# A change to a kernel

A Trainium2 kernel in raw Bass. Each change is traced through the code before it is run; then its result is given, and at the end why.

## The inputs

From the reference program:

~~~python
kernel_name = 'mk_flamingo_gated_d4_seqx_r4_f0add8'
~~~

The reference program's inputs, by name, type and shape:

~~~text
x: float32 [8, 256, 256]
ctx_768: float32 [8, 77, 192]
mask_BxS_bf1: bool [8, 256]
mask_BxS2_bf1: bool [8, 77]
g_xattn: float32 [4]
g_ffn: float32 [4]
L0_xattn_Wq: float32 [256, 128]
L0_xattn_Wk: float32 [192, 128]
L0_xattn_Wv: float32 [192, 256]
L0_xattn_W_film_in: float32 [256, 512]
L0_xattn_b_film_in: float32 [512]
L0_xattn_W_film_out: float32 [256, 512]
L0_xattn_b_film_out: float32 [512]
L0_xattn_g_norm_in: float32 [256]
L0_xattn_b_norm_in: float32 [256]
L0_xattn_g_norm_out: float32 [256]
L0_xattn_b_norm_out: float32 [256]
L0_xattn_g_ffn: float32 [256]
L0_xattn_b_ffn: float32 [256]
L0_xattn_W1: float32 [256, 1024]
L0_xattn_b1: float32 [1024]
L0_xattn_W2: float32 [1024, 256]
L0_xattn_b2: float32 [256]
L0_xattn_log_dt: float32 [256]
L0_xattn_A_re: float32 [256, 64]
L0_xattn_A_im: float32 [256, 64]
L0_xattn_C_re: float32 [256, 64]
L0_xattn_C_im: float32 [256, 64]
L0_xattn_D_skip: float32 [256]
L0_xattn_mod_gate: float32 []
L0_ffn_w_router: float32 [256, 8]
L0_ffn_w1: float32 [8, 256, 1024]
L0_ffn_b1: float32 [8, 1024]
L0_ffn_w2: float32 [8, 1024, 256]
L0_ffn_b2: float32 [8, 256]
L1_xattn_w_q: float32 [256, 1024]
L1_xattn_w_k: float32 [192, 1024]
L1_xattn_w_v: float32 [192, 1024]
L1_xattn_w_out: float32 [1024, 256]
L1_xattn_b_out: float32 [256]
L1_ffn_W1: float32 [8, 256, 1024]
L1_ffn_b1: float32 [8, 1024]
L1_ffn_W2: float32 [8, 1024, 256]
L1_ffn_b2: float32 [8, 256]
L1_ffn_Wr: float32 [256, 8]
L1_ffn_br: float32 [8]
L2_xattn_Wq: float32 [256, 1024]
L2_xattn_Wk: float32 [192, 1024]
L2_xattn_Wv: float32 [192, 1024]
L2_xattn_Wout: float32 [1024, 256]
L2_xattn_bout: float32 [256]
L2_ffn_router_w: float32 [8, 256]
L2_ffn_gate_w: float32 [8, 704, 256]
L2_ffn_up_w: float32 [8, 704, 256]
L2_ffn_down_w: float32 [8, 256, 704]
L3_xattn_Wq: float32 [256, 512]
L3_xattn_Wk: float32 [192, 512]
L3_xattn_Wv: float32 [192, 512]
L3_xattn_Wo: float32 [512, 256]
L3_xattn_bo: float32 [256]
L3_ffn_Wg: float32 [16, 256]
L3_ffn_We_gate: float32 [16, 128, 256]
L3_ffn_We_up: float32 [16, 128, 256]
L3_ffn_We_down: float32 [16, 256, 128]
L3_ffn_Ws_gate: float32 [512, 256]
L3_ffn_Ws_up: float32 [512, 256]
L3_ffn_Ws_down: float32 [256, 512]
L3_ffn_Wsg: float32 [1, 256]
~~~

## The kernel

This version passes the check below. Parts that the changes do not touch are left out, as marked.

~~~python
import math
from contextlib import ExitStack
import concourse.bass as bass
from concourse import mybir
F32 = mybir.dt.float32
F16 = mybir.dt.float16
U32 = mybir.dt.uint32
U8 = mybir.dt.uint8
ALU = mybir.AluOpType
ACT = mybir.ActivationFunctionType
X = mybir.AxisListType.X
P = 128
B, S, D = 8, 256, 256
NT = B * S // P
# ... lines 15 to 17 left out
GA = B * G
# ... lines 19 to 24 left out
NS4, LAGS = 64, S
# ... lines 26 to 28 left out
CAPACITY = int(1.5 * B * S * 2 / 8)
# ... lines 30 to 44 left out
def build(nc, a, out):
    ctx = ExitStack()
    with ctx:
# ... lines 48 to 52 left out
        xT = sb("xT", [P, 2, KD, B * S], F16)
# ... lines 54 to 89 left out
        xnd = nc.dram_tensor("normed_rows", [B * S, D], F32, kind="Internal").ap()
        xacc = nc.dram_tensor("residual_rows", [B * S + TROWS, D], F32, kind="Internal").ap()
# ... lines 92 to 136 left out
        prog = {"pe": [], "act": [], "dve": []}
# ... lines 138 to 158 left out
        class Norm:
# ... lines 160 to 164 left out
            def __init__(self, name, src, keep=None, affine=None, reloads=0, route=None):
                self.src, self.keep, self.affine, self.reloads, self.route = src, keep, affine, reloads, route
# ... lines 167 to 204 left out
            def dve_tiles(self):
                if self.keep is not None:
                    self.dve_kept(0)
                    with dve.Fori(0, NT // 4 - 1) as i:
# ... lines 209 to 213 left out
                with dve.Fori(0, NT // 4) as i:
# ... lines 215 to 228 left out
            def pe_tiles(self):
                if self.keep is not None:
                    for t in range(NT):
                        self.pe_tile(t, t % 4, self.keep[:, t, :])
                        if self.route and t >= 4:
                            self.route.logits(t - 4, self)
                    if self.route:
                        for t in range(NT - 4, NT):
                            self.route.logits(t, self)
                    return
                with pe.Fori(0, NT // 4) as i:
                    for k in range(4):
                        self.pe_tile(4 * i + k, k, xn[:, k])
            def act_tiles(self):
                with act.Fori(0, NT // 4) as i:
# ... lines 244 to 249 left out
        def norm_stage(n, stage):
# ... lines 251 to 254 left out
            prog["pe"] += [n.pe_tiles]
            if n.route is None:
                prog["dve"].append(lambda: barrier(dve, 2, stage))
                prog["act"].append(lambda: barrier(act, 1, stage))
                prog["pe"].append(lambda: barrier(pe, 0, stage))
        ROUTE_END = 3072
        ROUTE3_END = 4608
        WORK = ROUTE_END
        WSLOT = WORK + 5120
        ONEHOT = WSLOT + 8704
        route_sems = [sem("route_" + n) for n in ("logits_ready", "exp_arg_ready", "exp_ready", "chosen_ready",
                                                  "positions_ready", "tiles_ready", "one_hots_ready",
                                                  "tokens_ready", "lists_ready", "slots_ready",
                                                  "weights_ready", "weights_listed", "rows_ready")]
        class Route:
            def __init__(self, name, layer):
                self.layer = layer
                self.col, self.E = ROUTERS[layer]
                self.full, self.arg, self.ex, self.sel, self.pos, self.s_te, self.s_oh, self.s_tk, self.s_ls, self.s_ix, \
                    self.s_wr, self.s_wl, self.s_row = route_sems
                ne = self.ne = 16 if layer == 3 else 8
                self.rows_, self.nt_, self.cols_ = (P, 2 * STEPS3, 2 * STEPS3) if layer == 3 else (TROWS, NTILE, GATHERS)
                ntile, cols = self.nt_, self.cols_
                ar = Area()
                self.L = ar.f32(NT, 17)
                self.mx = ar.f32(NT, 8)
                self.ix = ar.f32(NT, 8)
                self.ixf = ar.f32(NT, 2)
                self.e = ar.f32(NT, 17)
                self.s = ar.f32(NT, 16)
                self.t = ar.f32(NT, 16)
                self.h = ar.f16(NT, 16)
                self.den = ar.f32(NT)
                self.oh = ar.f32(NT, 2, ne)
                self.pr = ar.f32(NT, 2, ne)
                self.pos2 = ar.f32(NT, ne)
                self.slot = ar.f32(NT, 2)
                self.thi = ar.f32(NT, 2)
                self.tlo = ar.f32(NT, 2)
                self.w2 = ar.f32(NT, 2)
                self.wh = ar.f16(2, NT, 2) if layer < 3 else None
                self.row = ar.f32(cols)
                self.pad = ar.f32(cols)
                self.to = ar.f32(cols).bitcast(U32) if layer < 3 else None
                self.from_ = ar.f32(NT, 2).bitcast(U32) if layer == 3 else None
                self.wsl = ar.f32(cols) if layer < 3 else None
                self.nt, self.base, self.cum = (ar.f32(ne) for _ in range(3))
                self.c88 = ar.f32(ne, ne)
                self.cmp = ar.f32(ntile, ne)
                self.tef, self.tel = ar.f32(ntile + 1), ar.f32(ntile + 1)
                self.te = ar.f32(ntile + 1).bitcast(U32)
                self.ids = ar.f32(cols).bitcast(U32)
                self.less = less[:] if layer < 3 else ar.f32(16, 16)
                assert ar.at <= (ROUTE3_END if layer == 3 else ROUTE_END), ar.at
                onehot = Area(ONEHOT)
                self.oh_lo = onehot.f16(2 * NT, P)
                self.oh_hi = onehot.f16(2 * NT, cols)
                self.oh_tok = onehot.f16(2 * NT, cols)
                self.end = onehot.at
            def tiles(self):
                layer, den, ne, rows_, ntile, cols = self.layer, self.den, self.ne, self.rows_, self.nt_, self.cols_
                total = ps[:, 5, NT * ne:NT * ne + ne]
                dve.tensor_scalar(self.nt, total, 1.0 / rows_, (rows_ - 1.0) / rows_ - 0.5 + 0.5 / rows_, ALU.mult, ALU.add)
                if layer == 1:
                    dve.tensor_reduce(den[:, 1:2], total, X, ALU.add)
# ... lines 320 to 326 stand in the diff
                    dve.tensor_copy(fits[:, 1:2], den[0:1, 2:3])
                dve.drain()
                dve.tensor_tensor(self.c88, bcast(self.nt, ne), self.less, ALU.mult)
                dve.drain()
                dve.tensor_reduce(self.base, self.c88, X, ALU.add)
                dve.drain()
                pos = ps[:, 5, 0:NT * ne].rearrange("p (t e) -> p t e", t=NT)
                dve.tensor_tensor(self.cum, self.base, self.nt, ALU.add)
                dve.scalar_tensor_tensor(self.pos2, bcast(self.base, NT), float(rows_), pos, ALU.mult, ALU.add)
                dve.drain()
                nth = iota16[0:1, 0:ntile].unsqueeze(2).to_broadcast([1, ntile, ne])
                dve.tensor_tensor(self.cmp[0:1], bcast(self.cum[0:1], ntile), nth, ALU.is_le)
                dve.tensor_tensor(self.pr, self.oh, self.pos2.unsqueeze(2).to_broadcast([P, NT, 2, ne]), ALU.mult)
                dve.drain()
                tef, tel = self.tef[0:1, 0:ntile], self.tel[0:1, 0:ntile]
                dve.tensor_reduce(tef, self.cmp[0:1], X, ALU.add)
                dve.tensor_reduce(self.slot, self.pr, X, ALU.add)
                dve.drain()
                dve.tensor_scalar(tef, tef, ne - 1.0, None, ALU.min)
                dve.tensor_scalar(self.thi, self.slot, 1.0 / P, 0.5 / P - 0.5, ALU.mult, ALU.add)
                dve.drain()
                if layer == 1:
                    dve.tensor_scalar(tel, iota16[0:1, 0:NTILE], 7.0, None, ALU.min)
                    dve.drain()
                    dve.tensor_tensor(tef, tef, tel, ALU.subtract)
                    dve.drain()
                    dve.tensor_scalar(tef, tef, den[0:1, 2:3], None, ALU.mult)
                    dve.drain()
                    dve.tensor_tensor(tef, tef, tel, ALU.add)
                    dve.drain()
                dve.tensor_copy(self.te[0:1, 0:ntile], tef)
                dve.tensor_scalar(self.thi, self.thi, ROUND, None, ALU.add)
                dve.drain().then_inc(self.s_te, 1)
                dve.tensor_scalar(self.thi, self.thi, ROUND, None, ALU.subtract)
                dve.drain()
                dve.scalar_tensor_tensor(self.tlo, self.thi, -float(P), self.slot, ALU.mult, ALU.add)
                dve.drain()
                for c in range(4):
                    n = slice(8 * c, 8 * c + 8)
                    hi, lo = (v[:, 4 * c:4 * c + 4, :].rearrange("p t k -> p (t k)").unsqueeze(2)
                              for v in (self.thi, self.tlo))
                    dve.tensor_tensor(self.oh_hi[:, n, :], bcast(iota16[:, 0:cols], 8),
                                      hi.to_broadcast([P, 8, cols]), ALU.is_equal)
                    dve.tensor_tensor(self.oh_lo[:, n, :], bcast(iota16[:], 8), lo.to_broadcast([P, 8, P]), ALU.is_equal)
                    dve.drain().then_inc(self.s_oh, 1)
            def lists(self):
                ne, cols = self.ne, self.cols_
                ids, w = ps[:, 6, 0:cols], wgt[:, :, 0:ne].unsqueeze(2).to_broadcast([P, NT, 2, ne])
                dve.tensor_tensor(self.oh, self.oh, w, ALU.mult)
                dve.drain()
                dve.tensor_reduce(self.w2, self.oh, X, ALU.add)
                dve.drain()
                dve.wait_ge(self.s_ls, self.layer + 1)
                dve.tensor_scalar(self.row, ids, 1.0, 0.0, ALU.subtract, ALU.max)
                dve.tensor_scalar(self.pad, ids, 0.0, None, ALU.is_equal)
                dve.drain()
                dve.tensor_copy(self.ids, self.row)
                if self.layer == 3:
                    dve.tensor_copy(self.from_, self.slot)
                dve.drain().then_inc(self.s_ix, 1)
                spare_rows = cst[:, C_TOK + NT:C_TOK + NT + 2]
                if self.layer == 3:
                    return
                dve.tensor_scalar(self.w2, self.w2, 1024.0, None, ALU.mult)
                pad = self.pad.rearrange("p (t q) -> p t q", q=2)
                dve.tensor_tensor(pad, pad, bcast(spare_rows, NTILE), ALU.mult)
# ... lines 393 to 402 left out
            def dve_slot_weights(self):
                dve.wait_ge(self.s_wl, self.layer + 1)
                dve.tensor_scalar(self.wsl, ps[:, 5, 0:GATHERS], 1.0 / 1024.0, None, ALU.mult)
                dve.drain().then_inc(self.s_row, 1)
# ... lines 407 to 413 left out
            def pe_part(self):
                ne, cols = self.ne, self.cols_
                pe.wait_ge(self.sel, self.layer + 1)
                pe.matmul(ps[:, 5, 0:NT * ne], tri[:], self.h[:, :, 0:ne], start=True, stop=True)
                for t in range(NT - 1):
                    rest = NT - 1 - t
                    src = self.h[:, t:t + 1, 0:ne].to_broadcast([P, rest, ne])
                    m = pe.matmul(ps[:, 5, (t + 1) * ne:NT * ne], ones[:], src, start=False,
                                  stop=True, skip_group_check=True)
                for t in range(NT):
                    m = pe.matmul(ps[:, 5, NT * ne:NT * ne + ne], ones[:], self.h[:, t, 0:ne], start=t == 0,
                                  stop=t == NT - 1)
                m.then_inc(self.pos, 1)
                for n in range(2 * NT):
                    if n % 8 == 0:
                        pe.wait_ge(self.s_tk, 4 * self.layer + n // 8 + 1)
                    m = pe.matmul(ps[:, 6, 0:cols], self.oh_lo[:, n, :], self.oh_tok[:, n, :], start=n == 0,
                                  stop=n == 2 * NT - 1)
                m.then_inc(self.s_ls, 1)
            def pe_slot_weights(self):
                pe.wait_ge(self.s_wr, self.layer + 1)
                for n in range(2 * NT):
                    for h, weighted in enumerate((self.oh_tok, self.oh_hi)):
                        m = pe.matmul(ps[:, 5, 0:GATHERS], self.oh_lo[:, n, :], weighted[:, n, :],
                                      start=n == 0 and h == 0, stop=n == 2 * NT - 1 and h == 1)
                m.then_inc(self.s_wl, 1)
# ... lines 440 to 449 left out
            def dve_part(self):
# ... lines 451 to 486 left out
                if layer == 3:
                    dve.tensor_tensor(self.less, bcast(iota, 16), iota.unsqueeze(2).to_broadcast([P, 16, 16]), ALU.is_lt)
                dve.drain()
                dve.wait_ge(self.ex, layer + 1)
                den = self.den[:]
                if layer == 2:
                    dve.tensor_reduce(den, e[:, :, 0:ne], X, ALU.add)
# ... lines 494 to 496 left out
                if layer != 2:
                    dve.tensor_reduce(den, s, X, ALU.add)
                    dve.drain()
                dve.reciprocal(den, den)
                dve.drain()
                dve.tensor_scalar(den, den, tg[:, 4 + layer:5 + layer], INV, ALU.mult, ALU.mult)
                dve.drain()
                dve.tensor_tensor(wgt[:, :, 0:ne], s, den.unsqueeze(2).to_broadcast([P, NT, ne]), ALU.mult)
# ... lines 505 to 512 left out
                if layer == 0:
                    dve.tensor_scalar(t2, ps[:, 5, 0:NT * 8].rearrange("p (t e) -> p t e", t=NT), float(CAPACITY), None, ALU.is_lt)
# ... lines 515 to 521 left out
        NCH = B * S // TOK
        Q = TOK // P
        class Ffn:
# ... lines 525 to 582 left out
            def pe_part(self):
# ... lines 584 to 633 left out
                self.schedule(pe.Fori, unit_up, unit_down, begin, end)
# ... lines 635 to 638 left out
            def act_part(self):
# ... lines 640 to 654 left out
                self.schedule(act.Fori, unit_up, nothing, nothing, nothing)
            def dve_part(self):
                def unit_up(i0, off, c, j):
                    n = self.unit(i0, off, c, j)
                    m, r, bk = self.cols[j], j % self.R, self.bank(j)
                    hf = ps[0:m, bk + 1 if self.gated else bk, :]
                    if self.gated:
                        dve.wait_ge(self.s_act, n + 1 + self.R)
                        dve.scalar_tensor_tensor(hf, hf, INV, self.hf[0:m, r, :], ALU.mult, ALU.mult)\
                            .then_inc(self.s_upfree, 1)
                    dve.wait_ge(self.s_hhi, n + 1)
                    dve.tensor_tensor(self.hh[0:m, r, 1, :], hf, self.hh[0:m, r, 0, :], ALU.subtract)\
                        .then_inc(self.s_h, 1)
                def unit_down(i0, off, c, j):
                    if not (self.each or j == self.nh - 1):
                        return
                    n = self.unit(i0, off, c, j)
                    dve.drain()
                    dve.wait_ge(self.s_hfree, n + 1 + self.R)
                    for q in range(Q):
                        t = c * Q + q
                        if self.each:
                            y = ps[:, 4 + 2 * (j % 2) + q // 2, (q % 2) * D:(q % 2 + 1) * D]
                        else:
                            y = ps[:, 4 + q, 0:D]
                        i = dve.scalar_tensor_tensor(self.dst[:, t, :], y, self.weight(t, i0 + off, j),
                                                     self.dst[:, t, :], ALU.mult, ALU.add)
                    i.then_inc(self.s_yfree, 1)
                self.schedule(dve.Fori, unit_up, unit_down, nothing, nothing)
        class Sorted:
            R, CR, LAG = 4, 4, 3
            def __init__(self, name, cols, act_fn, gated, route, before=None):
                self.name, self.cols, self.fn, self.gated = name, cols, act_fn, gated
                self.route, self.norm, self.layer = route, route.norm, route.layer
# ... lines 689 to 753 left out
            def walk(self, fori, eng):
                NH = self.NH
                def body(i, k, last):
                    nxt = (i, 1) if k == 0 else (i + 1, 0)
                    for j in range(NH):
                        nx = j + self.LAG
                        if nx < NH:
                            eng.up(i, k, nx)
                        elif not last:
                            eng.up(*nxt, nx - NH)
                        eng.down(i, k, j)
                        if j == self.turn_at and not last:
                            eng.turn(*nxt)
                eng.turn(0, 0)
                for j in range(self.LAG):
                    eng.up(0, 0, j)
                eng.slot_weights()
                with fori(0, NTILE // 2) as i:
                    body(i, 0, False)
                    body(i, 1, False)
                body(NTILE // 2, 0, True)
# ... lines 775 to 777 left out
            def sp_part(self, sp, hook):
                sp.wait_ge(s_end[2], self.norm.stage)
                sp.dma_start(xacc[0:B * S].rearrange("(t p) d -> p t d", p=P), x[:]).then_inc(s_xac, 16)
                if self.layer == 0:
                    sp.dma_start(xacc[B * S:B * S + TROWS].rearrange("(t p) d -> p t d", p=P), x[:, 0:2, :]).then_inc(s_xac, 16)
# ... lines 783 to 788 left out
                sp.wait_ge(self.route.s_te, self.layer + 1)
                n1, n2 = self.n1 // 2, self.n2 // 2
                for t in range(NTILE):
                    k = t % 2
                    e = sp.value_load(self.route.te[0:1, t:t + 1], min_val=0, max_val=7)
# ... lines 794 to 803 left out
        class SortedPE:
            def __init__(self, F):
                self.F, self.slot_weights = F, F.route.pe_slot_weights
# ... lines 807 to 866 left out
        class SortedDVE:
            def __init__(self, F):
                self.F, self.slot_weights = F, F.route.dve_slot_weights
            def turn(self, i, k):
                F = self.F
                dve.wait_ge(F.s_th, F.tile(i, k) + 1)
                dve.tensor_tensor(F.xe[:, k, 1, :], ps[:, 6 + k, :], F.xe[:, k, 0, :], ALU.subtract).then_inc(F.s_tl, 1)
            def up(self, i, k, j):
                F = self.F
                n, m, r = F.unit(i, k, j), F.cols[j], F.part(k, j)
                hf = F.up_out(k, j, 1 if F.gated else 0)
                if F.gated:
                    dve.wait_ge(F.s_act, n + 1)
                    dve.scalar_tensor_tensor(hf, hf, INV, F.hf[0:m, r, :], ALU.mult, ALU.mult).then_inc(F.s_upfree, 1)
                dve.wait_ge(F.s_hhi, n + 1)
                dve.tensor_tensor(F.hh[0:m, r, 1, :], hf, F.hh[0:m, r, 0, :], ALU.subtract).then_inc(F.s_h, 1)
            def down(self, i, k, j):
                F = self.F
                if j == F.NH - 1:
                    dve.wait_ge(F.s_hfree, F.unit(i, k, j) + 1)
                    dve.wait_ge(F.s_yf, F.tile(i, k) + 1)
                    for q in range(2):
                        m = dve.tensor_scalar(F.ysb[:, k, q * D:(q + 1) * D], ps[:, 4 + k, q * D:(q + 1) * D],
                                              F.route.wsl[:, bass.ds(4 * i + (2 * k + q), 1)], None, ALU.mult)
                    m.then_inc(F.s_y, 1)
        class SortedPool:
            def __init__(self, F, pool):
                self.F, self.pool = F, pool
            def run(self, hook):
                F, pool = self.F, self.pool
                pool.wait_ge(F.route.s_ix, F.layer + 1)
# ... lines 898 to 905 left out
            def rows(self, hook):
                F, pool = self.F, self.pool
                for t in range(NTILE):
                    if t >= 2:
                        pool.wait_ge(F.s_tf, F.tiles + t - 1)
                    for q in range(2):
                        n = 2 * t + q
                        pool.indirect_dma_start(F.xin[:, t % 2, q, :], None, xnd,
                                                bass.IndirectOffsetOnAxis(ap=F.route.ids[:, n:n + 1], axis=0))\
# ... lines 915 to 921 left out
            def add(self, t):
# ... lines 923 to 925 left out
                if t == 0:
                    pool.wait_ge(F.route.s_row, F.layer + 1)
# ... lines 928 to 931 left out
                for q in range(2):
                    n = 2 * t + q
                    pool.indirect_dma_start(xacc, bass.IndirectOffsetOnAxis(ap=F.route.to[:, n:n + 1], axis=0),
# ... lines 935 to 940 left out
        class Sparse:
            def __init__(self, route, prev):
                self.route, self.norm = route, route.norm
# ... lines 944 to 960 left out
            def sp_part(self, sp):
# ... lines 962 to 967 left out
                sp.wait_ge(self.route.s_te, 4)
                for t in range(2 * STEPS3):
                    e = sp.value_load(self.route.te[0:1, t:t + 1], min_val=0, max_val=15)
# ... lines 971 to 987 left out
            def pool_part(self, pool):
                pool.wait_ge(self.route.s_ix, 4)
                pool.wait_ge(s_xnd, 64 * 4)
                for t in range(2 * STEPS3):
                    pool.indirect_dma_start(self.xin[:, t, :], None, xnd,
                                            bass.IndirectOffsetOnAxis(ap=self.route.ids[:, t:t + 1], axis=0))\
# ... lines 994 to 996 left out
                for c in range(4):
                    for t in range(4 * c, 4 * c + 4):
                        for j in range(2):
                            pool.indirect_dma_start(self.yv[:, j, t, :], None, ysd,
                                                    bass.IndirectOffsetOnAxis(ap=self.route.from_[:, t, j:j + 1], axis=0))\
# ... lines 1002 to 1006 left out
            def pe_part(self):
                for c in range(2):
                    pe.wait_ge(self.s_in[c], 32 * self.rounds[c] + 16 * STEPS3)
                self.pe_turn(0)
                self.pe_turn(1)
                self.pe_up(0)
                for s_ in range(STEPS3):
                    if s_ + 2 < STEPS3:
                        self.pe_turn(s_ + 2)
                    if s_ + 1 < STEPS3:
                        self.pe_up(s_ + 1)
                    self.pe_down(s_)
# ... lines 1019 to 1077 left out
            def dve_part(self):
                self.dve_turn(0)
                self.dve_turn(1)
                self.dve_up(0)
                for s_ in range(STEPS3):
                    if s_ + 2 < STEPS3:
                        self.dve_turn(s_ + 2)
                    if s_ + 1 < STEPS3:
                        self.dve_up(s_ + 1)
                for c in range(4):
                    dve.wait_ge(self.s_yv(c), 32 * self.rounds[c % 2] + (16 * STEPS3 if c < 2 else 0) + 128)
                    for t in range(4 * c, 4 * c + 4):
                        for j in range(2):
                            m = dve.scalar_tensor_tensor(x[:, t, :], self.yv[:, j, t, :], self.route.w2[:, t, j:j + 1],
                                                         x[:, t, :], ALU.mult, ALU.add)
                            dve.drain()
                    m.then_inc(self.s_h, 1)
# ... lines 1095 to 1107 left out
        class Attn:
            def __init__(self, name, jobq, jobk, inner, dh, layer, merged, before=None):
# ... lines 1110 to 1116 left out
                self.q = ar.f16(2, self.NC, S)
                self.o = ar.f16(2, self.NC, S)
# ... lines 1119 to 1132 left out
                self.pT = ar.f16(2, 2, self.NB, S)
# ... lines 1134 to 1147 left out
                self.tr0 = before.tr0 + 16 * B * before.G if before else 0
# ... lines 1149 to 1151 left out
            def events(self, T):
                G_, last = self.G, B * self.G
# ... lines 1154 to 1164 left out
                if 0 <= T - 3 < last:
                    pb, pg = divmod(T - 3, G_)
                    ev.append(("pvhalf" if self.merged and pg % 2 == 0 else "pv", pb, pg))
                    if not self.merged and pg % 2 == 1 and pb + 1 < B:
                        ev.append(("v", pb + 1, pg // 2))
                if T < last and b + 1 < B and not self.merged:
# ... lines 1171 to 1173 left out
                if T < last and self.merged and g % 2 == 0:
                    if g > 0 and b + 1 < B:
# ... lines 1176 to 1184 left out
            def plan(self):
# ... lines 1186 to 1192 left out
                self.tail = [e for T in range(B * G_, B * G_ + 4) for e in self.events(T)]
                self.tail_act = [e for T in range(B * G_, B * G_ + 4) for e in self.uses_first(T)]
                bodies = [[e for T in range(b * G_, (b + 1) * G_) for e in self.events(T)] for b in range(B)]
                self.bodies_act = [[e for T in range(b * G_, (b + 1) * G_) for e in self.uses_first(T)] for b in range(B)]
                rel = [[(k, b - n, g) for k, b, g in body] for n, body in enumerate(bodies)]
                self.bodies = bodies
                self.h = next(h for h in range(B) if rel[h] == rel[B - 2])
                assert all(r == rel[self.h] for r in rel[self.h:B - 1])
# ... lines 1201 to 1214 left out
            def walk(self, fori, eng):
                on_act = isinstance(eng, AttnACT)
                bodies, tail = (self.bodies_act, self.tail_act) if on_act else (self.bodies, self.tail)
                for e in self.first:
                    eng.event(*e, 0)
                for body in bodies[:self.h]:
                    for e in body:
                        eng.event(*e, 0)
                with fori(0, B - 1 - self.h) as i:
                    for e in bodies[self.h]:
                        eng.event(*e, i)
                for e in bodies[B - 1] + tail:
                    eng.event(*e, 0)
# ... lines 1228 to 1302 left out
            def q_entries(self, i):
                r = []
                for c0 in range(0, self.NC, 2):
                    def fill(bk, c0=c0):
                        for c in range(2):
                            for k in range(KD):
                                m = mm3(ps[:, bk, c * S:(c + 1) * S], lambda h: self.wq(h, k, c0 + c),
                                        lambda h: xT[:, h, k, bass.ds(i * S, S)], k == 0, k == KD - 1)
# ... lines 1311 to 1315 left out
        class AttnPE:
# ... lines 1317 to 1364 left out
            def pv(self, g, bk, k):
                A = self.A
                if A.merged:
                    at = 0 if k == "pvhalf" else S
                    for kc in range(5):
                        rows = A.kc[kc]
                        m = mm3(ps[:, bk, at:at + S], lambda h: A.v[0:rows, h, kc, g * P:(g + 1) * P],
                                lambda h: A.pT[0:rows, g % 2, h, kc, :], kc == 0, kc == 4)
                else:
                    for c in range(2):
                        for b in range(2):
                            hd = 2 * c + b
                            col = (4 * g + hd) * A.dh
                            m = mm3(ps[b * 64:(b + 1) * 64, bk, c * S:(c + 1) * S],
# ... lines 1379 to 1470 left out
        class AttnSP:
            def __init__(self, A, sp):
                self.A, self.sp = A, sp
            def run(self, between):
                A, sp = self.A, self.sp
                for T in range(B * A.G):
# ... lines 1477 to 1494 left out
        def attn_stage(A, stage):
            A.odrain = odrain(A)
            def pe_part():
                for j in sorted({A.jobq, A.jobk}):
                    pe.wait_ge(s_w, j + 1)
                if not A.merged:
                    pe.wait_ge(A.s_z, 1)
                A.walk(pe.Fori, AttnPE(A))
                pe.drain().then_inc(s_wfree, len({A.jobq, A.jobk}))
                barrier(pe, 0, stage)
            def act_part():
                if not A.merged:
                    act.wait_ge(A.s_z, 1)
                A.walk(act.Fori, AttnACT(A))
                barrier(act, 1, stage)
            def dve_part():
                if not A.merged:
                    dve.memset(A.k[:, :, :, :].rearrange("p h c n -> p (h c n)"), 0.0)
                    dve.memset(A.hl[:].rearrange("p r t h (c n) -> p (r t h c) n", n=P)[:, :, G:P], 0.0)
                else:
                    dve.memset(A.hl[:].rearrange("p r t h n -> p (r t h) n")[:, :, GA:5 * P], 0.0)
                dve.tensor_scalar(sm[:, 4, 0:1], tg[:, A.layer:A.layer + 1], INV, None, ALU.mult)
                if A.merged:
                    dve.drain()
                else:
                    dve.drain().then_inc(A.s_z, 1)
                A.walk(dve.Fori, AttnDVE(A))
                barrier(dve, 2, stage)
            prog["pe"].append(pe_part)
            prog["act"].append(act_part)
            prog["dve"].append(dve_part)
# ... lines 1526 to 1529 left out
        class KGen:
# ... lines 1531 to 1567 left out
            def dve_part(self):
# ... lines 1569 to 1667 left out
            def pe_part(self):
                pe.wait_ge(self.s_t, 1)
                for g in range(D // 8):
                    l = self.e2[:, 8 * g:8 * g + 8, :].rearrange("p d a -> p (d a)")
                    r = self.e1[:, 8 * g:8 * g + 8, :].rearrange("p d a -> p (d a)")
                    m = pe.matmul(ps[:, g // 4, (g % 4) * P:(g % 4 + 1) * P], l, r, start=True, stop=True)
                    if g % 4 == 3:
                        m.then_inc(self.s_k, 1)
            def store(self):
# ... lines 1677 to 1680 left out
                for e in range(8):
                    act.dma_start(kdram[:, 127:127 + S, :].rearrange("(g e) (a b) c -> e a g (b c)", e=8, b=16)[e],
# ... lines 1683 to 1691 left out
        tz = L0.f16(TR, TG, S, 2)
# ... lines 1693 to 1696 left out
        class Attn0:
            def __init__(self):
                ar = Area(ystart)
                self.q = ar.f16(2, S)
# ... lines 1701 to 1707 left out
                self.den = ar.f32(2, H0)
                self.am = ar.f32(2, G)
                self.amT = ar.f16(2, S)
                self.mb = ar.f32(B, G)
# ... lines 1712 to 1715 left out
                assert ar.at <= tz0 + TR * TG * S
# ... lines 1717 to 1733 left out
            def walk(self, fori, step):
                step(-1, False, False, True)
                step(0, False, True, True)
                with fori(0, B - 2) as i:
                    step(i + 1, True, True, True)
                step(B - 1, True, True, False)
                step(B, True, False, False)
            def pe_part(self):
                pe.wait_ge(s_w, J_X0 + 1)
                pe.wait_ge(self.s_z, 1)
                self.walk(pe.Fori, self.pe_step)
            def pe_step(self, i, prev, rounds, nxt):
# ... lines 1746 to 1750 left out
                if prev:
# ... lines 1752 to 1754 left out
                    for k in range(KC):
                        m = mm3(ps[0:G, 4, S:S + D], cx(i - 1, k), self.w0(2304 + 256 + k * D, D, CP), k == 0, k == KC - 1)
                if nxt:
                    for k in range(KC):
                        mm3(ps[:, 0, 0:G], self.w0(2304 + k * P, P, CP), cx(i + 1, k), k == 0, k == KC - 1)
                    for k in range(KD):
                        m = mm3(ps[:, 0, P:P + S], self.w0(k * P, P), lambda h: xT[:, h, k, bass.ds((i + 1) * S, S)],
# ... lines 1762 to 1764 left out
                if prev:
                    for c in range(KD):
                        m = mm3(ps[:, 5, c * S:(c + 1) * S], lambda h: self.v[0:G, h, c * P:(c + 1) * P],
# ... lines 1768 to 1774 left out
                if prev:
                    pe.wait_ge(self.s_lo, 3 * q + 2)
                    pe.wait_ge(s_pst, film_steps[0])
                    for t in range(2):
                        for bank, at in ((self.FIN[t], 256), (self.FOUT[t], 1280)):
                            r0 = 2 * D * (at == 1280)
                            pe.matmul(ps[:, bank, :], ones[0:33, :], frow[0:33, r0:r0 + 2 * D], start=True, stop=False)
                            for k in range(KD):
                                m = mm3(ps[:, bank, :], lambda h: xT[:, h, k, bass.ds((i - 1) * S + t * P, P)],
# ... lines 1784 to 1794 left out
            def act_part(self):
                act.wait_ge(self.s_z, 1)
                self.walk(act.Fori, self.act_step)
            def act_step(self, i, prev, rounds, nxt):
                q = i + 1
                act.wait_ge(self.s_f, 3 * q + 1)
                if prev:
                    act.activation(self.amT[0:G, 0, :], ps[0:G, 4, 0:S], ACT.Copy)
                    m = act.activation(self.v[0:G, 0, :], ps[0:G, 4, S:S + D], ACT.Copy, scale=INV)
                if nxt:
                    for o, v in self.kblocks(0):
                        act.activation(o, v, ACT.Copy, scale=INV)
                    m = act.activation(self.q[:, 0, :], ps[:, 0, P:P + S], ACT.Copy, scale=INV)
# ... lines 1808 to 1823 left out
                act.activation(xT[:, 0, :, bass.ds((i - 1) * S, S)], shaped(ps[:, 5, :], (KD, S)), ACT.Copy)\
# ... lines 1825 to 1837 left out
            def dve_part(self):
                dve.tensor_tensor(iota16[:].rearrange("p (a b) -> p a b", b=16),
                                  cst[:, C_K16:C_K16 + 8].unsqueeze(2).to_broadcast([P, 8, 16]),
                                  bcast(iota, 8), ALU.add)
                dve.tensor_tensor(less[:], bcast(iota[:, 0:8], 8), iota[:, 0:8].unsqueeze(2).to_broadcast([P, 8, 8]), ALU.is_lt)
                dve.tensor_scalar(tok1[:], cst[:, C_TOK:C_TOK + NT], 1.0, None, ALU.add)
                dve.wait_ge(s_rows, N_ROWS)
                dve.tensor_copy(self.mb[:].rearrange("p a b -> p (a b)"), mk8[:])
                dve.tensor_copy(tmk[:], tm8[:])
                dve.memset(self.k[:].rearrange("p a b -> p (a b)"), 0.0)
                dve.drain()
                dve.tensor_scalar(self.mb[:], self.mb[:], -NEG, NEG, ALU.mult, ALU.add)
                dve.tensor_scalar(tmk[:], tmk[:], 1.0 / H0, None, ALU.mult)
                dve.scalar_tensor_tensor(sm[:, 5], mean[:], -1.0, rstd[:], ALU.mult, ALU.mult)
                dve.drain().then_inc(self.s_z, 1)
                self.walk(dve.Fori, self.dve_step)
            def dve_step(self, i, prev, rounds, nxt):
# ... lines 1855 to 1863 left out
                if prev:
                    dve.tensor_tensor(self.amT[0:G, 1, :], ps[0:G, 4, 0:S], self.amT[0:G, 0, :], ALU.subtract)
                    m = dve.scalar_tensor_tensor(self.v[0:G, 1, :], ps[0:G, 4, S:S + D], INV, self.v[0:G, 0, :],
                                                 ALU.mult, ALU.subtract)
                if nxt:
                    for (o, v), (oh, _) in zip(self.kblocks(1), self.kblocks(0)):
                        dve.scalar_tensor_tensor(o, v, INV, oh, ALU.mult, ALU.subtract)
                    m = dve.scalar_tensor_tensor(self.q[:, 1, :], ps[:, 0, P:P + S], INV, self.q[:, 0, :],
# ... lines 1872 to 1875 left out
                if prev:
                    dve.wait_ge(self.s_hi, 2 * q + 2)
                    dve.tensor_tensor(xT[:, 1, :, bass.ds((i - 1) * S, S)], shaped(ps[:, 5, :], (KD, S)),
                                      xT[:, 0, :, bass.ds((i - 1) * S, S)], ALU.subtract).then_inc(self.s_lo, 1)
# ... lines 1880 to 1895 left out
                dve.tensor_reduce(self.den[:], self.e[:], X, ALU.add)
                dve.drain()
                dve.reciprocal(self.den[:], self.den[:])
                dve.drain()
                dve.tensor_tensor(self.den[:], self.den[:],
                                  tmk[:, bass.ds(2 * i, 2)].unsqueeze(2).to_broadcast([P, 2, H0]), ALU.mult)
                dve.drain()
                dve.tensor_tensor(self.e[:], self.e[:], self.den[:].unsqueeze(3).to_broadcast([P, 2, H0, G]), ALU.mult)
# ... lines 1904 to 1934 left out
        class Conv:
# ... lines 1936 to 1940 left out
            def act_part(self):
                with act.Fori(0, D // TG // TR) as i:
                    for par in range(TR):
                        g = TR * i + par
                        act.wait_ge(self.s_tfree, g + 1)
                        src = bass.AP(tensor=kdram.tensor, offset=g * (TG * KROW * 2),
                                      ap=[[2, P], [KROW * 2, TG], [1, 2 * S]])
                        act.dma_start(tz[:, par].rearrange("p d l c -> p d (l c)"), src).then_inc(self.s_t[par], 16)
            def pe_part(self):
                with pe.Fori(0, D // TG // TR) as i:
                    for par in range(TR):
                        g = TR * i + par
                        pe.wait_ge(self.s_t[par], 16 * (i + 1))
                        pe.wait_ge(self.s_yfree, g + 1)
                        for k in range(TG):
                            d = g * TG + k
                            o = ps[:, par, k * NT:(k + 1) * NT]
                            def uu(h, a0=0, st=1):
                                return u[:, h, a0::st, bass.ds(d, 1)].rearrange("p t o -> p (t o)")
                            mm3(o, lambda h: tz[:, par, k, 0:P, h], lambda h: uu(h), True, True)
                            for a_, b_ in ((0, 0), (0, 1), (1, 0)):
                                m = pe.matmul(o[:, 1::2], tz[:, par, k, P:2 * P, a_], uu(b_, 0, 2), start=False,
                                              stop=True, skip_group_check=True)
                        m.then_inc(self.s_y, 1)
                        pe.drain().then_inc(self.s_tfree, 1)
                pe.drain().then_inc(s_wfree, 1)
            def dve_part(self):
                with dve.Fori(0, D // TG // TR) as i:
                    for par in range(TR):
                        g = TR * i + par
                        dve.wait_ge(self.s_y, g + 1)
                        yg, fg, xg = (v[:, :, bass.ds(g * TG, TG)].rearrange("p t d -> p d t") for v in (y, f0s, xtext))
                        dve.tensor_tensor(yg, shaped(ps[:, par, 0:TG * NT], (TG, NT)), fg, ALU.mult).then_inc(self.s_yfree, 1)
                        dve.drain()
                        dve.tensor_tensor(yg, yg, xg, ALU.add)
# ... lines 1976 to 1984 left out
        def norm(n):
            n.stage = stage[0]
            norm_stage(n, stage[0])
            if n.route is None:
                stage[0] += 1
        kg = KGen()
        prog["dve"].append(kg.dve_part)
        prog["act"].append(kg.act_part)
        prog["pe"].append(kg.pe_part)
        prog["dve"].append(lambda: dve.wait_ge(kg.s_kd, 160))
        finish_stage()
        prog["dve"].append(lambda: dve.wait_ge(s_x, 16))
        prog["pe"].append(lambda: pe.wait_ge(s_cdone, 1))
        prog["act"].append(lambda: act.wait_ge(s_cdone, 1))
        def load_rows():
            act.dma_start(rows[:], a["rows"].partition_broadcast(P)).then_inc(s_rows, 16)
        prog["act"].append(load_rows)
        norm(Norm("n0", x, keep=xtext))
        inner_stats = Norm("n0in", xtext)
        prog["dve"].append(inner_stats.dve_stats)
        prog["act"].append(inner_stats.act_stats)
        a0 = Attn0()
        prog["dve"].append(a0.dve_part)
        prog["act"].append(a0.act_part)
        prog["pe"].append(a0.pe_part)
        finish_stage()
        cv = Conv()
        prog["dve"].append(cv.dve_part)
        prog["act"].append(cv.act_part)
        prog["pe"].append(cv.pe_part)
        finish_stage()
        norm(Norm("n0f", y, affine=(row(R_GF), row(R_BF))))
        no_weight = lambda t, e, j: INV
        mlp_up = lambda w, g, k, j: w[:, k * 1024 + j * P:k * 1024 + (j + 1) * P]
        mlp_down = lambda w, j: w[:, 2048 + j * D:2048 + (j + 1) * D]
        f0 = Ffn("mlp0", J_F0, 0, [P] * 8, ACT.Gelu, mlp_up, mlp_down, False, 0, 0, no_weight, y, single=True)
        prog["dve"].append(f0.dve_part)
        prog["act"].append(f0.act_part)
        prog["pe"].append(lambda: pe.wait_ge(s_tmp, N_TMP + 64))
        prog["pe"].append(f0.pe_part)
        last0 = Norm("n0out", y)
        def out0():
            dve.drain()
            last0.dve_stats()
            with dve.Fori(0, NT) as t:
                last0.normalise(xn[:, 0], t)
                dve.drain()
                dve.tensor_tensor(xn[:, 0], xn[:, 0], row(R_GOUT), ALU.mult)
                dve.drain()
                dve.tensor_tensor(xn[:, 0], xn[:, 0], row(R_BOUT), ALU.add)
                dve.drain()
                dve.scalar_tensor_tensor(x[:, t, :], xn[:, 0], tg[:, 0:1], x[:, t, :], ALU.mult, ALU.add)
                dve.drain()
        prog["dve"].append(out0)
        prog["act"].append(last0.act_stats)
        finish_stage()
        def route(layer):
            r = Route(f"route{layer}", layer)
            r.norm = Norm(f"n{layer}e", x, keep=Area(ROUTE3_END if layer == 3 else ROUTE_END).f32(NT, D), route=r)
            norm(r.norm)
            prog["dve"].append(r.dve_part)
            prog["act"].append(r.act_part)
            prog["pe"].append(r.pe_part)
            if layer == 3:
                finish_stage()
            return r
        def experts(F, dense=None):
            def act_part():
                F.walk(act.Fori, SortedACT(F))
                F.added(act)
                for c in range(4):
                    act.dma_start(x[:, 4 * c:4 * c + 4, :], xacc[4 * c * P:4 * (c + 1) * P].rearrange("(t p) d -> p t d", p=P))\
                        .then_inc(s_xr[c], 16)
            def act_dense():
                dense.act_part()
                for c in range(4):
                    act.drain().then_inc(s_xr[c], 16)
            def either(eng, sparse, full):
                if dense is None:
                    return sparse()
                with eng.If(fits_of(eng, F.route.layer)):
                    sparse()
                with eng.Else():
                    full()
            prog["dve"].append(lambda: either(dve, lambda: F.walk(dve.Fori, SortedDVE(F)), dense and dense.dve_part))
            prog["act"].append(lambda: either(act, act_part, dense and act_dense))
            prog["pe"].append(lambda: either(pe, lambda: F.walk(pe.Fori, SortedPE(F)), dense and dense.pe_part))
        def ffn(f):
            prog["dve"].append(f.dve_part)
            prog["act"].append(f.act_part)
            prog["pe"].append(f.pe_part)
        by_expert = lambda t, e, j: wgt[:, bass.ds(t, 1), bass.ds(e, 1)].rearrange("p a b -> p (a b)")
        e0 = Sorted("moe0", [P] * 8, ACT.Relu, False, route(0))
        experts(e0)
        finish_stage()
        norm(n1 := Norm("n1", x, keep=Area(ROUTE_END).f32(NT, D), reloads=1))
        attn_stage(a1 := Attn("a1", J_X1, J_X1 + 1, 1024, 64, 1, False), stage[0])
        stage[0] += 1
        e1 = Sorted("moe1", [P] * 8, ACT.Gelu, False, route(1))
        experts(e1, Ffn("dense1", 0, 4, [P] * 8, ACT.Gelu, None, None, False, 72, 9, by_expert, x, area=ONEHOT, experts=e1, before=f0))
        finish_stage()
        norm(n2 := Norm("n2", x, keep=Area(ROUTE_END).f32(NT, D), reloads=2))
        attn_stage(a2 := Attn("a2", J_X2, J_X2 + 1, 1024, 128, 2, True, a1), stage[0])
        stage[0] += 1
        cols2 = [P] * 5 + [64]
        e2 = Sorted("moe2", cols2, ACT.Silu, True, route(2), before=e0)
        experts(e2)
        finish_stage()
        norm(n3 := Norm("n3", x, keep=Area(ROUTE_END).f32(NT, D), reloads=3))
        attn_stage(a3 := Attn("a3", J_X3, J_X3, 512, 64, 3, False, a2), stage[0])
        stage[0] += 1
        r3 = route(3)
        up3s = lambda w, g, k, j: w[:, g * 1024 + k * 512 + j * P:g * 1024 + k * 512 + (j + 1) * P]
        down3s = lambda w, j: w[:, 2048 + j * D:2048 + (j + 1) * D]
        shared = lambda t, e, j: wgt[:, bass.ds(t, 1), 16:17].rearrange("p a b -> p (a b)")
        ffn(Ffn("shared3", J_SH, 0, [P] * 4, ACT.Silu, up3s, down3s, True, None, None, shared, x, single=True, area=r3.end))
        finish_stage()
        e3 = Sparse(r3, e2)
        prog["dve"].append(e3.dve_part)
        prog["act"].append(e3.act_part)
        prog["pe"].append(e3.pe_part)
        finish_stage()
        class Piece:
            def __init__(self, src, rows_, n, job=None, at=0, first=False, last=False, dram=None):
                self.src, self.rows, self.n, self.job, self.at = src, rows_, n, job, at
                self.first, self.last, self.dram = first, last, dram
                self.number = len(pieces)
                self.staged = sum(p.dram is not None for p in pieces)
                self.last_of_group = False
                pieces.append(self)
        pieces = []
        def job_pieces(job, parts):
            r = []
            for n, (src, rows_, at) in enumerate(parts):
                w = src.shape[1]
                r.append(Piece(src, rows_, w, job=job, at=at, first=n == 0, last=n == len(parts) - 1).number)
            return r
        def halves(name):
            v = a[name]
            h = v.shape[1] // 2
            return [(v[:, 0:h], v.shape[0], 0), (v[:, h:2 * h], v.shape[0], h)]
        def expert_pieces(name, layer, cuts):
            r = []
            for e in range(8):
                for n, (c0, c1) in enumerate(cuts):
                    at = c0 + (8 if layer < 2 and n == 1 else 0)
                    r.append(Piece(a[name][e][:, c0:c1], P, c1 - c0,
                                   dram=wd[layer][e][:, at:at + c1 - c0]).number)
                if layer == 2:
                    r.append(Piece(a[name + "r"][e], 64, D, dram=wd[2][e][:, 4096:4096 + D]).number)
            pieces[r[-1]].last_of_group = True
            return r
        HOOKS = {}
        full_cuts = [(0, 2048), (2048, 4096)]
        STREAM = job_pieces(J_X0, [(a["wx0"][:, 0:1280], P, 0), (a["wx0"][:, 1280:2304], P, 1280), (a["wx0c"], CP, 2304)])
# ... lines 2140 to 2153 left out
        for F, ps_ in HOOKS.items():
# ... lines 2155 to 2226 left out
        def _(sp):
# ... lines 2228 to 2259 left out
            for step_ in STREAM:
# ... lines 2261 to 2266 left out
                elif isinstance(step_, Attn):
# ... lines 2268 to 2278 left out
                    assert len(beside) <= step_.G * B // (1 if step_ is a3 else 2)
# ... lines 2280 to 2360 left out
def kernel(**inputs):
# ... lines 2362 to 2423 left out
    return c(res.results[0]["out_x"].transpose(1, 0, 2).reshape(B, S, D))
~~~

## The check

Each version is built for the chip and then run in the instruction-level simulator with its race detector on. The run must end, and the outputs must be finite and agree with the reference within bounds. A version can fail by a data race, a semaphore race, a deadlock, NaN or inf, wrong values, a read of memory that it has not written, or a refusal by the build. The simulator fills memory that was never written with NaN and refuses most reads of bytes that still belong to an earlier tile.

## Change 1, to the kernel above

~~~diff
--- before.py
+++ after.py
@@ -320,7 +320,7 @@
                 dve.drain()
                 dve.tensor_scalar(self.nt, self.nt, ROUND, None, ALU.add)
                 if layer == 1:
-                    dve.tensor_scalar(den[:, 2:3], den[:, 1:2], 2.0 * B * S + 0.5, None, ALU.is_lt)
+                    dve.tensor_scalar(den[:, 2:3], den[:, 1:2], 0.5, None, ALU.is_lt)
                 dve.drain()
                 dve.tensor_scalar(self.nt, self.nt, ROUND, None, ALU.subtract)
                 if layer == 1:
~~~

### Trace

1. There is one hunk, in `Route.tiles`, under `if layer == 1`. The immediate of the `is_lt` that writes `den[:, 2:3]` goes from `2.0 * B * S + 0.5` = 4096.5 to 0.5. It touches the `den` column 2, then `fits[:, 1:2]` and `tef`. No shape, bank, semaphore or address changes.

2. What does the compare read? `dve.tensor_reduce(den[:, 1:2], total, X, ALU.add)` sums `ps[:, 5, NT * ne:NT * ne + ne]`. Those are the ones-matmul counts of `self.h` over 16 row tiles. For 2048 tokens with two chosen experts the sum is 4096. The old result is 4096 < 4096.5, so 1.0. The new result is 4096 < 0.5, so 0.0. A `drain` stands between the reduction and the compare, as the `dve.drain()` above `self.nt ... ROUND` shows. The instruction stays legal: fp32 SBUF, fp32 immediate.

3. Who reads column 2? `dve.tensor_copy(fits[:, 1:2], den[0:1, 2:3])` reads it after a drain. It is also the pointer scalar of `dve.tensor_scalar(tef, tef, den[0:1, 2:3], None, ALU.mult)`. Both follow drains. The `den` column is finite and written in each case.

4. What does `te` become? `tel` = min(iota, 7). The code forms (tef − tel)·0 + tel = tel. The tile list is 0, 1, ..., 7, then 7 for all later tiles. The `value_load` bounds are 0 and 7, so trip 0 loads 0, trip 7 loads 7 and the last loads 7. No out-of-range expert is addressed. The sorted order is replaced by one expert per tile, which is what a dense walk over eight experts consumes.

5. Which branch runs? `with eng.If(fits_of(eng, F.route.layer))` takes `sparse()` for 1 and `full()` for 0. DVE, ACT and PE all use `either` with the same flag, so all three should go to `Ffn("dense1", ...)`. Layers 0 and 2 pass `dense=None`, and their `tiles` never enter the `layer == 1` lines, so they are unaffected. Could one engine read an older flag? `fits_of` is left out; the copy itself is unaltered, and it comes before the drain that raises `s_te`.

6. Are the dense values right? `by_expert` picks `wgt[:, t, e]`. `wgt` is `s` times the reciprocal denominator, gate and `INV`, where `s` is masked for layer 1 (the `layer != 2` branch reduces `s`). An expert not chosen has weight 0, so adding all eight contributions into `x` equals the sum of two. In the Gelu path `hf` is scaled alike. The only capacity clamp printed is under `layer == 0`, so none is lost here. The values agree up to rounding.

7. Does skipping the sorted walk starve someone? Pool waits `s_tf` in `rows`, `s_row` and `s_y` in its adds, and SP waits for freed weights. `dve_slot_weights` and its `s_row` increment are skipped in the dense branch. Layer 2 waits `s_row` at 3, so its total must be made up. The Pool branch handling and the dense compensation (in lines 584 to 638, 898 to 940) are left out. The printed call gives `dense1` the bases 72 and 9, `experts=e1` and `before=f0`, and `act_dense` does `act.drain().then_inc(s_xr[c], 16)` four times, matching four reload DMAs. The printed accounting thus balances for `s_xr`; the rest is not shown.

8. Can dense DVE writes of `x` race with SP's `sp.dma_start(xacc[0:B * S]..., x[:])`? That DMA is issued after `s_end[2]`, before SP waits for `s_te`. The Trainium skill's DMA page says only the full completion semaphore proves a DMA has finished, so the queue position alone is not enough. `then_inc(s_xac, 16)` exists; its waiters are in left-out lines. Nothing printed shows either a wait or its absence for the dense side.

9. Does the scratch overlap? `area=ONEHOT` lays the dense `hh` over `oh_lo`. Its reader in `pe_part` is PE, whose list matmuls precede the branch on the same engine; the Trainium skill states that matmuls complete in program order. The dense `hh` is written after later PE output, so those reads are over. The slot-weight readers are skipped.

10. Forecast: the change forces a complete, purpose-built fallback that computes the same sum. The riskiest access is the dense DVE update of `x` beside SP's read of it, with semaphore totals for layer 2 next. No printed line exposes a fault, and `act_dense` with the reserved bases suggests balanced counts. A pass is the likelier outcome.

Verdict before the run: it passes the check (chance of passing: 73 in 100).

### Result

The version deadlocked.

~~~text
DeadlockException: Deadlock detected!
simulate(): machine quiescent with 7 timeline(s) still parked — deadlock:
  The program has branches, so an instruction said to be still to come may never run.
  Core 0: DVE is stuck at I-22908 (TensorScalarPtr, kernel.py:405): route_weights_listed (Sem139) is 2 and must be >= 3. PE I-9248 (Matmult, kernel.py:437) would have added 1, but PE has gone past it and it hasn't run.
  Core 0: ACT is stuck at I-17745 (Activation, kernel.py:864): moe2_gate_product_done (Sem234) is 3 and must be >= 4. DVE I-22922 (TensorScalarPtr, kernel.py:880) would add 1, but comes 5 instructions after I-22908, where DVE is stuck; 38 more instructions would add to it.
  Core 0: SP is stuck at I-24367 (FusedRegOps, just before kernel.py:797): moe0_act_done (Sem185) is 188 and must be >= 190. ACT I-17741 (Activation, kernel.py:858) adds 1 on each pass of its loop, and ACT is stuck in that loop at I-17745; 38 more instructions would add to it.
  Core 0: PE is stuck at I-24677 (FusedRegOps, just before kernel.py:825): moe0_xe_ready (Sem179) is 26 and must be >= 27. DVE I-22928 (TensorTensor, kernel.py:873) would add 1, but comes 8 instructions after I-22908, where DVE is stuck; 25 more instructions would add to it.
  Core 0: PL is stuck at I-5000 (EventSemaphore, just before kernel.py:934): moe0_y_copied (Sem189) is 25 and must be >= 26. ACT I-18339 (Activation, kernel.py:1077) would add 1, but comes 307 instructions after I-17745, where ACT is stuck; 26 more instructions would add to it.
~~~

## Trying a fix

The first line of the message puts DVE in `dve_slot_weights` of layer 2, with `route_weights_listed` at 2 and 3 needed. `route_sems` are shared by all layers, and each wait asks for `layer + 1`. `pe_slot_weights` adds one in layer 0 and one in layer 2. In layer 1 the new immediate 0.5 makes the flag 0, so PE takes `dense.pe_part` and skips its increment of `s_wl`. The ACT, SP, PE and Pool lines follow from the stopped DVE. The same slip is printed for DVE: `Ffn.dve_part` never adds the skipped `s_row`, which step 7 noted, and Pool needs 3 of it in layer 2. A repair can supply one increment of each in the dense branch, from its usual engine, so that sparse runs keep their counts.

~~~diff
--- before.py
+++ after.py
@@ -2060,4 +2060,10 @@
                 for c in range(4):
                     act.drain().then_inc(s_xr[c], 16)
+            def dve_dense():
+                dense.dve_part()
+                dve.drain().then_inc(F.route.s_row, 1)
+            def pe_dense():
+                dense.pe_part()
+                pe.drain().then_inc(F.route.s_wl, 1)
             def either(eng, sparse, full):
                 if dense is None:
@@ -2067,7 +2073,7 @@
                 with eng.Else():
                     full()
-            prog["dve"].append(lambda: either(dve, lambda: F.walk(dve.Fori, SortedDVE(F)), dense and dense.dve_part))
+            prog["dve"].append(lambda: either(dve, lambda: F.walk(dve.Fori, SortedDVE(F)), dve_dense))
             prog["act"].append(lambda: either(act, act_part, dense and act_dense))
-            prog["pe"].append(lambda: either(pe, lambda: F.walk(pe.Fori, SortedPE(F)), dense and dense.pe_part))
+            prog["pe"].append(lambda: either(pe, lambda: F.walk(pe.Fori, SortedPE(F)), pe_dense))
         def ffn(f):
             prog["dve"].append(f.dve_part)
~~~

Both totals now reach 2 after layer 1 and 3 in layer 2 on either branch, and each addition stays ordered on the engine that made the earlier ones. No buffer or bank is touched. The remaining risks are a left-out line that already makes up `s_row`, and another count or wrong values hidden behind the stop. The first run had already carried the dense layer into layer 2 with no race reported, so a pass is likely. Chance of passing: 83 in 100.

The patched version passed the check.

The run confirms that the dense branch can run once `s_wl` and `s_row` are both raised in it. The `s_row` increment was not tested alone, so the runs do not show whether a left-out line already made it up, and no run was made on a chip. The patch cures the fault and gives up no part of the change. One phrase of the try is too wide: not each wait on `route_sems` asks for `layer + 1`, since `s_tk` is waited at `4 * self.layer + n // 8 + 1`.

## Why change 1 failed

The code decides the case: a wait for an absolute count on a semaphore that all layers share needs every earlier layer to add its part, whichever branch it takes. In the passing kernel the lines were safe because 4096 < 4096.5 kept layer 1 on the sorted walk. A chip would hang too: the Trainium skill's page on hangs lists unsatisfiable semaphore waits as a cause.

The trace in hindsight. Step 7 went wrong. It saw that the `s_row` increment is skipped and that "Layer 2 waits `s_row` at 3, so its total must be made up", then closed on `s_xr`, a different semaphore, with "The printed accounting thus balances". It never counted `s_wl`. The bases 72 and 9 and `before=f0` were taken as evidence for semaphores they were not shown to serve.

The printed code was enough to doubt it. `slot_weights` is called in `Sorted.walk`, and `Ffn.dve_part` is printed whole with no `s_row` increment in it. In the printed lines `then_inc(self.s_wl, 1)` stands only in `pe_slot_weights`. Part of `Ffn.pe_part` is left out, so the printed code alone does not exclude a compensating increment there; the message does.

Step 5 was also wrong to call layers 0 and 2 "unaffected": they take no new branch, but layer 2 shares the counts of layer 1. Step 10 repeated the "balanced counts" claim and built the forecast on it.

Step 8's question about SP's read of `x` stayed open. The patched version adds no wait on `s_xac`, yet it passed with the race detector on, so the simulator found no race there; the lines that order the two accesses are not printed.

To carry over. When a change sends one layer down another branch, count for every semaphore shared across layers the increments that the skipped branch alone performs, and compare with the next layer's absolute wait such as `layer + 1`. A balance shown for one semaphore says nothing about its neighbours.
